# LoRA conditioning matmuls padded to the full 128×128 array, with the first-phase SBUF layout rearranged, and the expert loop's issue order retuned

A Trainium2 kernel in raw Bass, reviewed for correctness before it was run.

## The reference

~~~python
import numpy as np
import jax
import jax.numpy as jnp
def _softmax(x, axis=-1):
    return jax.nn.softmax(x, axis=axis)
def _gelu(x):
    return jax.nn.gelu(x, approximate=True)
def _silu(x):
    return jax.nn.silu(x)
def _sigmoid(x):
    return jax.nn.sigmoid(x)
def _layernorm(x, axis=-1, eps=1e-05):
    m = jnp.mean(x, axis=axis, keepdims=True)
    v = jnp.var(x, axis=axis, keepdims=True)
    return (x - m) / jnp.sqrt(v + eps)
def _scatter_add(tgt, idx, src, axis=0):
    return tgt.at[idx].add(src)
def _segment_sum(src, seg, n):
    return jax.ops.segment_sum(src, seg, n)
kernel_name = 'mk_adaln_ffn_d2_seqx_r4_a8d78d'
def setup_inputs(seed: int=0):
    np.random.seed(seed)
    _w = jnp.asarray
    def _rec_inputs():
        import jax
        import jax.numpy as jnp
        _rk = jax.random.key(seed)
        x = -7.109e-05 + 0.9999 * jax.random.normal(jax.random.fold_in(_rk, 1), (8, 512, 256), jnp.float32)
        _lenS = 512 - jax.random.randint(jax.random.fold_in(_rk, 7), (8,), 0, max(1, 512 // 4) + 1, jnp.int32)
        _lenS2 = 512 - jax.random.randint(jax.random.fold_in(_rk, 8), (8,), 0, max(1, 512 // 4) + 1, jnp.int32)
        itok_B_0_3 = jax.random.randint(jax.random.fold_in(_rk, 11), (8,), 0, 4, jnp.int32)
        itok_B_0_8 = jax.random.randint(jax.random.fold_in(_rk, 12), (8,), 0, 9, jnp.int32)
        return (x, itok_B_0_3, itok_B_0_8)
    x, itok_B_0_3, itok_B_0_8 = _rec_inputs()
    def _L0_cond_setup():
        import jax, jax.numpy as jnp
        import numpy as np
        D = 256
        RANK = 16
        ALPHA = 16.0
        SCALING = ALPHA / RANK
        N_LANG = 4
        B, S = (32, 512)
        key = jax.random.key(seed)
        k1, k2, k3, k4, k5 = jax.random.split(key, 5)
        x = jax.random.normal(k1, (B, S, D), dtype=jnp.float32)
        language_ids = jax.random.randint(k2, (B,), 0, N_LANG, dtype=jnp.int32)
        lora_A = jax.random.normal(k3, (N_LANG, RANK, D), dtype=jnp.float32) * 0.02
        lora_B = jax.random.normal(k4, (N_LANG, D, RANK), dtype=jnp.float32) * 0.02
        lang_embed = jax.random.normal(k5, (N_LANG, D), dtype=jnp.float32) * 0.02
        return {'x': x, 'language_ids': language_ids, 'lora_A': lora_A, 'lora_B': lora_B, 'lang_embed': lang_embed}
    _L0_cond_all = _L0_cond_setup()
    _L0_cond_in = {k: v for k, v in _L0_cond_all.items() if k in ('lora_A', 'lora_B', 'lang_embed')}
    del _L0_cond_all
    def _L0_ffn_setup():
        import jax, jax.numpy as jnp
        import numpy as np
        QMAX = 127.0
        def _ste_round(v):
            return v + jax.lax.stop_gradient(jnp.round(v) - v)
        def _act_fake_quant(x, clip_factor):
            scale = jax.nn.sigmoid(clip_factor) * jnp.max(jnp.abs(x)) / QMAX
            return jnp.clip(_ste_round(x / scale), -QMAX - 1.0, QMAX) * scale
        def _weight_fake_quant(w):
            scale = jnp.max(jnp.abs(w), axis=1, keepdims=True) / QMAX
            return jnp.clip(_ste_round(w / scale), -QMAX - 1.0, QMAX) * scale
        key = jax.random.key(seed)
        k1, k2, k3, k4 = jax.random.split(key, 4)
        B, S, H, I = (8, 2048, 256, 704)
        return {'x': jax.random.normal(k1, (B, S, H), dtype=jnp.float32), 'clip_x': jnp.full((1,), 4.0, dtype=jnp.float32), 'clip_down': jnp.full((1,), 4.0, dtype=jnp.float32), 'w_gate': jax.random.normal(k2, (I, H), dtype=jnp.float32) * 0.02, 'w_up': jax.random.normal(k3, (I, H), dtype=jnp.float32) * 0.02, 'w_down': jax.random.normal(k4, (H, I), dtype=jnp.float32) * 0.02}
    _L0_ffn_all = _L0_ffn_setup()
    _L0_ffn_in = {k: v for k, v in _L0_ffn_all.items() if k in ('clip_x', 'clip_down', 'w_gate', 'w_up', 'w_down')}
    del _L0_ffn_all
    def _L1_cond_setup():
        import jax, jax.numpy as jnp
        import numpy as np
        LN_EPS = 1e-05
        key = jax.random.key(seed)
        ks = jax.random.split(key, 8)
        B, S, H, A, L = (32, 512, 256, 64, 10)
        return {'hidden_states': jax.random.normal(ks[0], (B, S, H), dtype=jnp.float32), 'language_ids': jax.random.randint(ks[1], (B,), 0, L, dtype=jnp.int64), 'W1': jax.random.normal(ks[2], (L, H, A), dtype=jnp.float32) * (1.0 / np.sqrt(H)), 'b1': jnp.zeros((L, A), dtype=jnp.float32), 'W2': jax.random.normal(ks[3], (L, A, H), dtype=jnp.float32) * (1.0 / np.sqrt(A)), 'b2': jnp.zeros((L, H), dtype=jnp.float32), 'gamma': jnp.ones((L, H), dtype=jnp.float32), 'beta': jnp.zeros((L, H), dtype=jnp.float32)}
    _L1_cond_all = _L1_cond_setup()
    _L1_cond_in = {k: v for k, v in _L1_cond_all.items() if k in ('W1', 'b1', 'W2', 'b2', 'gamma', 'beta')}
    del _L1_cond_all
    def _L1_ffn_setup():
        import jax, jax.numpy as jnp
        import numpy as np
        NUM_EXPERTS_TOTAL = 9
        TOP_K = 2
        key = jax.random.key(seed)
        k0, k1, k2, k3, k4 = jax.random.split(key, 5)
        B, S, H, I = (2, 512, 256, 704)
        E = NUM_EXPERTS_TOTAL
        x = jax.random.normal(k0, (B, S, H), dtype=jnp.float32)
        Wr = jax.random.normal(k1, (H, E), dtype=jnp.float32) * 0.02
        Wg = jax.random.normal(k2, (E, H, I), dtype=jnp.float32) * 0.02
        Wu = jax.random.normal(k3, (E, H, I), dtype=jnp.float32) * 0.02
        Wd = jax.random.normal(k4, (E, I, H), dtype=jnp.float32) * 0.02
        return {'x': x, 'Wr': Wr, 'Wg': Wg, 'Wu': Wu, 'Wd': Wd}
    _L1_ffn_all = _L1_ffn_setup()
    _L1_ffn_in = {k: v for k, v in _L1_ffn_all.items() if k in ('Wr', 'Wg', 'Wu', 'Wd')}
    del _L1_ffn_all
    return {'x': x, 'itok_B_0_3': itok_B_0_3, 'itok_B_0_8': itok_B_0_8, 'L0_cond_lora_A': _L0_cond_in['lora_A'], 'L0_cond_lora_B': _L0_cond_in['lora_B'], 'L0_cond_lang_embed': _L0_cond_in['lang_embed'], 'L0_ffn_clip_x': _L0_ffn_in['clip_x'], 'L0_ffn_clip_down': _L0_ffn_in['clip_down'], 'L0_ffn_w_gate': _L0_ffn_in['w_gate'], 'L0_ffn_w_up': _L0_ffn_in['w_up'], 'L0_ffn_w_down': _L0_ffn_in['w_down'], 'L1_cond_W1': _L1_cond_in['W1'], 'L1_cond_b1': _L1_cond_in['b1'], 'L1_cond_W2': _L1_cond_in['W2'], 'L1_cond_b2': _L1_cond_in['b2'], 'L1_cond_gamma': _L1_cond_in['gamma'], 'L1_cond_beta': _L1_cond_in['beta'], 'L1_ffn_Wr': _L1_ffn_in['Wr'], 'L1_ffn_Wg': _L1_ffn_in['Wg'], 'L1_ffn_Wu': _L1_ffn_in['Wu'], 'L1_ffn_Wd': _L1_ffn_in['Wd']}
def reference(x, itok_B_0_3, itok_B_0_8, L0_cond_lora_A, L0_cond_lora_B, L0_cond_lang_embed, L0_ffn_clip_x, L0_ffn_clip_down, L0_ffn_w_gate, L0_ffn_w_up, L0_ffn_w_down, L1_cond_W1, L1_cond_b1, L1_cond_W2, L1_cond_b2, L1_cond_gamma, L1_cond_beta, L1_ffn_Wr, L1_ffn_Wg, L1_ffn_Wu, L1_ffn_Wd):
    import jax
    import jax.numpy as jnp
    def _L0_cond_ref(x, language_ids, lora_A, lora_B, lang_embed):
        import jax, jax.numpy as jnp
        import numpy as np
        D = 256
        RANK = 16
        ALPHA = 16.0
        SCALING = ALPHA / RANK
        N_LANG = 4
        B, S = (32, 512)
        A = lora_A[language_ids]
        Bm = lora_B[language_ids]
        emb = lang_embed[language_ids]
        t = jnp.einsum('bsd,brd->bsr', x, A)
        lora_out = jnp.einsum('bsr,bdr->bsd', t, Bm) * SCALING
        return lora_out + emb[:, None, :]
    def _L0_ffn_ref(x, clip_x, clip_down, w_gate, w_up, w_down):
        import jax, jax.numpy as jnp
        import numpy as np
        QMAX = 127.0
        def _ste_round(v):
            return v + jax.lax.stop_gradient(jnp.round(v) - v)
        def _act_fake_quant(x, clip_factor):
            scale = jax.nn.sigmoid(clip_factor) * jnp.max(jnp.abs(x)) / QMAX
            return jnp.clip(_ste_round(x / scale), -QMAX - 1.0, QMAX) * scale
        def _weight_fake_quant(w):
            scale = jnp.max(jnp.abs(w), axis=1, keepdims=True) / QMAX
            return jnp.clip(_ste_round(w / scale), -QMAX - 1.0, QMAX) * scale
        xq = _act_fake_quant(x, clip_x[0])
        gate = jnp.einsum('bsh,ih->bsi', xq, _weight_fake_quant(w_gate))
        up = jnp.einsum('bsh,ih->bsi', xq, _weight_fake_quant(w_up))
        h = _act_fake_quant(jax.nn.silu(gate) * up, clip_down[0])
        return jnp.einsum('bsi,hi->bsh', h, _weight_fake_quant(w_down))
    def _L1_cond_ref(hidden_states, language_ids, W1, b1, W2, b2, gamma, beta):
        import jax, jax.numpy as jnp
        import numpy as np
        LN_EPS = 1e-05
        w1 = W1[language_ids]
        w2 = W2[language_ids]
        h = jnp.einsum('bsh,bha->bsa', hidden_states, w1) + b1[language_ids][:, None, :]
        h = jax.nn.relu(h)
        adapted = jnp.einsum('bsa,bah->bsh', h, w2) + b2[language_ids][:, None, :]
        x = hidden_states + adapted
        mean = jnp.mean(x, axis=-1, keepdims=True)
        var = jnp.mean(jnp.square(x - mean), axis=-1, keepdims=True)
        normed = (x - mean) * jax.lax.rsqrt(var + LN_EPS)
        return normed * gamma[language_ids][:, None, :] + beta[language_ids][:, None, :]
    def _L1_ffn_ref(x, Wr, Wg, Wu, Wd):
        import jax, jax.numpy as jnp
        import numpy as np
        NUM_EXPERTS_TOTAL = 9
        TOP_K = 2
        B, S, H = x.shape
        E = NUM_EXPERTS_TOTAL
        T = B * S
        logits = jnp.einsum('bsh,he->bse', x, Wr)
        probs = jax.nn.softmax(logits, axis=-1)
        topk_w, topk_idx = jax.lax.top_k(probs, TOP_K)
        topk_w = topk_w / jnp.sum(topk_w, axis=-1, keepdims=True)
        xf = x.reshape(T, H)
        wf = topk_w.reshape(T, TOP_K)
        idxf = topk_idx.reshape(T, TOP_K)
        cw = jnp.zeros((T, E), dtype=x.dtype).at[jnp.arange(T)[:, None], idxf].add(wf)
        gate = jax.nn.silu(jnp.einsum('th,ehi->tei', xf, Wg))
        hidden = gate * jnp.einsum('th,ehi->tei', xf, Wu)
        out = jnp.einsum('tei,eih,te->th', hidden, Wd, cw)
        return out.reshape(B, S, H)
    x = x + _L0_ffn_ref(_L0_cond_ref(x, itok_B_0_3, L0_cond_lora_A, L0_cond_lora_B, L0_cond_lang_embed), L0_ffn_clip_x, L0_ffn_clip_down, L0_ffn_w_gate, L0_ffn_w_up, L0_ffn_w_down)
    x = x + _L1_ffn_ref(_L1_cond_ref(x, itok_B_0_8, L1_cond_W1, L1_cond_b1, L1_cond_W2, L1_cond_b2, L1_cond_gamma, L1_cond_beta), L1_ffn_Wr, L1_ffn_Wg, L1_ffn_Wu, L1_ffn_Wd)
    return x
_drawn_inputs = setup_inputs
def setup_inputs(seed=0):
    import zlib
    import numpy as np
    out = dict(_drawn_inputs(seed))
    spreads = {'L1_cond_b1': (0.0, 2.0),
     'L1_cond_b2': (0.0, 2.0),
     'L1_cond_gamma': (1.0, 0.6),
     'L1_cond_beta': (0.0, 2.0)}
    factors = {'L0_cond_lora_A': 8.0,
     'L0_cond_lora_B': 8.0,
     'L0_cond_lang_embed': 8.0,
     'L0_ffn_w_gate': 8.0,
     'L0_ffn_w_up': 8.0,
     'L0_ffn_w_down': 8.0,
     'L1_cond_W1': 27.208,
     'L1_cond_W2': 24.544,
     'L1_ffn_Wr': 23.944,
     'L1_ffn_Wg': 21.336,
     'L1_ffn_Wu': 8.0,
     'L1_ffn_Wd': 8.0}
    for name, (base, spread) in spreads.items():
        noise = np.random.default_rng([zlib.crc32(name.encode()), seed]).standard_normal(out[name].shape)
        drawn = base * np.exp(spread * noise) if base else spread * noise
        out[name] = jnp.asarray(drawn.astype(out[name].dtype))
    for name, factor in factors.items():
        out[name] = (out[name] * factor).astype(out[name].dtype)
    return out
~~~

## The kernel before

This version passed the check below.

Parts that the change does not touch are left out, as marked.

~~~python
from contextlib import ExitStack
import concourse.bass as bass
from concourse import mybir
P = 128
T = 4096
H = 256
I = 704
NB = 8
E = 9
REG = T + P
TILES = T * 2 // P + E - 1
DUMMY = E * REG
ROWS = DUMMY + P
PAY = 260
EW = 4 * I + 6 * H
MAGIC = 12582912.0
ALU = mybir.AluOpType
ACT = mybir.ActivationFunctionType
F32 = mybir.dt.float32
BF16 = mybir.dt.bfloat16
I32 = mybir.dt.int32
F16 = mybir.dt.float16
AX = mybir.AxisListType.X
AXY = mybir.AxisListType.XY
RMAX = bass.bass_isa.ReduceOp.max
CW = [P] * 5 + [I - 5 * P]
PW = [2 * I, 2 * I, 6 * H]
EXPO = 0x7F800000
SLOT = 6 * H
class Queues:
    def __init__(self, nc, ctx):
        self.nc, self.ctx = nc, ctx
        self.lists = {k: [] for k in ("pe", "act", "dve", "pool", "sp")}
        self.sems, self.count = {}, {}
        self.seen = {k: {} for k in self.lists}
    def wait(self, eng, marks):
        for name, value in marks:
            if self.seen[eng].get(name, 0) < value:
                self.seen[eng][name] = value
                s = self.sems[name]
                self.lists[eng].append(lambda e, s=s, v=value: e.wait_ge(s, v))
    def put(self, eng, name, waits, build, by=1):
        self.wait(eng, [w for w in waits if w is not None])
        if name is None:
            self.lists[eng].append(build)
            return None
        if name not in self.sems:
            self.sems[name] = self.ctx.enter_context(self.nc.semaphore("s_" + name))
            self.count[name] = 0
        self.count[name] += by
        s = self.sems[name]
        self.lists[eng].append(lambda e: build(e).then_inc(s, by))
        return (name, self.count[name])
    def dma(self, eng, name, waits, build):
        return self.put(eng, name, waits, build, 16)
def build_program(nc, x, xT, id0, id1, loraA, loraB, emb, clips, wg, wu, wd, W1, b1, W2, b2, gam, bet,
                  Wr, Wg, Wu, Wd, out):
    ctx = ExitStack()
    with ctx:
        q = Queues(nc, ctx)
        put, dma = q.put, q.dma
        Xs = nc.dram_tensor("rows", (ROWS, PAY), F32, kind="Internal").ap()
        big = ctx.enter_context(nc.sbuf_tensor("big", [P, E * EW], F32))
        small = ctx.enter_context(nc.sbuf_tensor("small", [P, 14000], F32))
        ps = ctx.enter_context(nc.psum_tensor("ps", [P, 8, 512], F32))
# ... lines 66 to 91 left out
        RB = carve(small, a, [E])
# ... lines 93 to 103 left out
        cl = carve(small, a, [2])
        sig = carve(small, a, [2])
        sc = carve(small, a, [16])
        swg = carve(small, a, [3, 6])
        rwg = carve(small, a, [3, 6])
        cs = carve(small, a, [2, 6])
        mx = carve(small, a, [NB])
        hmx = carve(small, a, [NB + 1])
        SD = carve(small, a, [H])
        wd_at = a[0]
        wdT = carve(small, a, [6, H], BF16)
        WrS = carve(small, a, [2, E])
        padT = carve(small, a, [PAY])
        wsum = carve(small, a, [27])
        wsb = carve(small, a, [28], BF16)
        wun = carve(small, a, [27])
        wunx = carve(small, a, [27])
        wsc = carve(small, a, [27])
        key = carve(small, a, [E])
        perm = carve(small, a, [E + 1])
        permI = carve(small, a, [E], I32)
        io9 = carve(small, a, [E])
        xsc = carve(small, a, [8])
        spread = carve(small, a, [P])
        common = a[0] = a[0] + -a[0] % 8
        a = [common]
        xin = carve(small, a, [2, 2, 512])
        AT = carve(small, a, [NB, 32])
        BT = carve(small, a, [NB, H])
        embS = carve(small, a, [NB, 2])
        tT = carve(small, a, [2, 512])
        xq = carve(small, a, [2, 1024], BF16)
        wgT = carve(small, a, [2, 6 * P], BF16)
        wuT = carve(small, a, [2, 6 * P], BF16)
        sgb = carve(small, a, [4, 512])
        ub = carve(small, a, [2, 512])
        dg = carve(small, a, [2, P])
        assert a[0] <= 14000, a
        a = [common]
        W1S = carve(small, a, [3, P])
        b1S = carve(small, a, [3, 1])
        W2S = carve(small, a, [3, H])
        gS = carve(small, a, [3, H])
        bS = carve(small, a, [3, H])
        a7 = [7 * EW]
        hq = carve(big, a7, [2, 6, 256], BF16)
        x1 = carve(big, a7, [3, 512])
        x1T = carve(big, a7, [2, 512])
        assert a7[0] <= 8 * EW
        xk = carve(small, a, [2, 512])
        hT1 = carve(small, a, [2, 256])
        yb = carve(small, a, [2, 512])
        st6 = carve(small, a, [2, 2, 6])
        mv = carve(small, a, [2, 2, 2])
        vpe = carve(small, a, [2, 2])
        rstd = carve(small, a, [2, 2])
        nm = carve(small, a, [2, 2])
        nb = carve(small, a, [2, 2])
        pay_at = a[0]
        pay = [carve(small, a, [4, PAY]) for _ in range(4)]
        lnT = carve(small, a, [2, 512])
        Lg, Eq, L2, pos = [carve(small, a, [4, E]) for _ in range(4)]
# ... lines 166 to 172 left out
        OH = carve(small, a, [2, 36], BF16)
# ... lines 174 to 180 left out
        GE = carve(small, a, [TILES, E])
        GA = carve(small, a, [TILES, E])
# ... lines 183 to 187 left out
        U = [carve(small, a, [TILES]) for _ in range(3)]
# ... lines 189 to 200 left out
        a[0] += -a[0] % 8
        hTE.append(carve(small, a, [11, P], F16))
        raw8 = carve(small, a, [SLOT])
        assert a[0] <= 14000, a
# ... lines 205 to 211 left out
        qd = stage[:, 0:704].bitcast(BF16).rearrange("p (c n) -> p c n", c=2)
        k0 = put("pool", "const", [], lambda e: e.memset(ident, 0.0))
        put("pool", "const", [], lambda e: e.memset(tri, 0.0))
        put("pool", "const", [], lambda e: e.memset(onesb, 1.0))
        put("pool", "const", [], lambda e: e.memset(onesf, 1.0))
        put("pool", "const", [], lambda e: e.memset(mhalf, -0.5))
        k0 = put("pool", "const", [], lambda e: e.memset(padT, 0.0))
        put("pool", "const", [k0], lambda e: e.affine_select(out=ident, in_=ident, compare_op=ALU.not_equal,
            fill=1.0, base=0, pattern=[[-1, P]], channel_multiplier=1))
        put("pool", "const", [], lambda e: e.affine_select(out=tri, in_=tri, compare_op=ALU.is_ge,
            fill=1.0, base=0, pattern=[[-1, P]], channel_multiplier=1))
        put("pool", "const", [], lambda e: e.iota(D4, [[0, 4], [-1, E]], base=E, channel_multiplier=0,
            allow_small_or_imprecise_dtypes=True))
        put("pool", "const", [], lambda e: e.iota(RB, [[REG, E]], base=0, channel_multiplier=0,
            allow_small_or_imprecise_dtypes=True))
        put("pool", "const", [], lambda e: e.iota(base, [[REG, E]], base=0, channel_multiplier=0,
            allow_small_or_imprecise_dtypes=True))
        put("pool", "const", [], lambda e: e.iota(io9, [[1, E]], base=0, channel_multiplier=0,
            allow_small_or_imprecise_dtypes=True))
        put("pool", "const", [], lambda e: e.memset(perm[:, E:E + 1], float(E)))
        put("pool", "const", [], lambda e: e.iota(io72, [[1, TILES]], base=0, channel_multiplier=0,
            allow_small_or_imprecise_dtypes=True))
        put("pool", "const", [], lambda e: e.iota(pcol, [[0, 1]], base=0, channel_multiplier=1,
            allow_small_or_imprecise_dtypes=True))
        k0 = put("pool", "const", [k0], lambda e: e.iota(padT[:, 259:260].bitcast(I32), [[0, 1]], base=T,
                 channel_multiplier=1))
        kid = put("pool", "const", [k0], lambda e: e.tensor_copy(identb, ident))
        for z in (wgT, wuT):
            kz = put("dve", "edge", [], lambda e, z=z: e.memset(z[:, :, I:6 * P], 0.0))
        put("dve", "edge", [], lambda e: e.memset(stg[64:128, 5, :], 1.0))
        kedge = put("dve", "edge", [], lambda e: e.memset(stu[64:128, 5, :], 1.0))
        hl = {}
        AHEAD = 6
        def slot_in(n):
            k, j = divmod(n, 3)
            o = 3 * EW + n * SLOT if n < AHEAD else 8 * EW + (n % 2) * SLOT
            return raw8[:, 0:PW[j]] if k == E - 1 else bigf[:, o:o + PW[j]]
        def col(v, n):
            return v[:, n:n + 1]
        def halves_out(n):
            k, j = divmod(n, 3)
            w = PW[j] // 2
            o = k * EW + j * I
            hi, lo = bigf[:, o:o + w], bigf[:, o + EW // 2:o + EW // 2 + w]
            return hi.bitcast(F16), lo.bitcast(F16)
        def half_load(n, eng="sp"):
            k, j = divmod(n, 3)
            v, nm = slot_in(n), f"hp{n}" if n < AHEAD else f"hl{n % 2 if k < E - 1 else 2}"
            def load(e):
                x_ = bass.ds(expert(e, eng, k), 1)
                if j < 2:
                    return e.dma_start(v, (Wg, Wu)[j][x_].rearrange("a p n -> p (a n)"))
                s_ = q.sems[nm]
                v3 = v.rearrange("p (c n) -> p c n", c=6)
                e.dma_start(v3[:, 0:5, :], Wd[x_, 0:640].rearrange("a (c p) n -> p (a c) n", p=P)).then_inc(s_, 16)
                e.dma_start(v3[0:64, 5, :], Wd[x_, 640:704].rearrange("a p n -> p (a n)")).then_inc(s_, 16)
                return e.dma_start(v3[64:128, 5, :], Wd[x_, 640:704].rearrange("a p n -> p (a n)"))
            if j == 2:
                if nm not in q.sems:
                    q.sems[nm] = ctx.enter_context(nc.semaphore("s_" + nm))
# ... lines 272 to 277 left out
            else:
                free = hl["lo", n - 1] if j else tk["rows"]
            hl["in", n] = dma(eng, nm, [tk["perm"], free], load)
        held = {}
        def expert(e, eng, k):
# ... lines 283 to 285 left out
        def half_sum(n, waits=()):
            m = put("act", "hsum", [hl["in", n], *waits], lambda e: e.activation(
                halves_out(n)[0], slot_in(n), ACT.Square, accum_out=col(wsum, n)))
            hl["sum", n] = put("act", "hsum", [m], lambda e: e.activation(col(wsb, n), col(wsum, n), ACT.Copy))
        def half_top(n, bank, waits=()):
            hl["top", n] = put("pe", "htopp", [hl["sum", n], hl.get(("sc", n - 1)), *waits], lambda e: e.matmul(
# ... lines 292 to 304 left out
        def half_hi(n):
            hl["hi", n] = put("act", "hhi", [hl["sc", n]], lambda e: e.activation(
                halves_out(n)[0], slot_in(n), ACT.Copy, scale=col(wsc, n)))
        def half_lo(n):
            w = PW[n % 3]
            hi, lo = halves_out(n)
            hl["lo", n] = m = put("dve", "hlo", [hl["hi", n]], lambda e: e.scalar_tensor_tensor(
                lo, slot_in(n), col(wsc, n), hi, ALU.mult, ALU.subtract))
            if n % 3 == 2:
                hl["lo", n] = put("dve", "hlo", [m], lambda e: e.tensor_copy(lo[64:128, 5 * H:6 * H], hi[64:128, 5 * H:6 * H]))
        def unscale(n):
            k, j = divmod(n, 3)
            src = col(wun if j == 2 else wunx, n)
            t0 = -(-16 * k // 3)
            hl["U", n] = put("dve", "U", [hl["sc", n], hl.get(("x", n)), hl.get(("U", n - 3)), tk["one_of"]], lambda e: e.scalar_tensor_tensor(
                U[j][:, t0:TILES], one_of[:, t0:TILES, k], src, U[j][:, t0:TILES], ALU.mult, ALU.add))
        dma("sp", "ids", [], lambda e: e.dma_start(ids[0:1, 0:8], id0))
        lid = dma("sp", "ids", [], lambda e: e.dma_start(ids[0:1, 8:16], id1))
        def load_w(name, dst, src):
            dma("sp", name, [], lambda e: e.dma_start(dst[:, 0:5, :], src[0:640].rearrange("(c p) h -> p c h", p=P)))
            return dma("sp", name, [], lambda e: e.dma_start(dst[0:64, 5, :], src[640:704]))
        lx = []
        cdone = [None] * NB
        tdone = [None] * NB
        def load_x(b, waits):
            lx.append(dma("sp", f"xin{b % 2}", waits, lambda e: e.dma_start(
                xin[:, b % 2], xT[:, :, 512 * b:512 * b + 512].rearrange("c p n -> p c n"))))
        lora = []
        def load_lora(b):
            def three(e):
                v = e.value_load(ids[0:1, b:b + 1], min_val=0, max_val=3)
                s = q.sems[f"lora{b}"]
                e.dma_start(AT[:, b:b + 1, :], loraA[bass.ds(v, 1)].rearrange("a p k -> p a k")).then_inc(s, 16)
                e.dma_start(BT[0:16, b:b + 1, :], loraB[bass.ds(v, 1)].rearrange("a r d -> r a d")).then_inc(s, 16)
                return e.dma_start(embS[:, b:b + 1, :], emb[bass.ds(v, 1)].rearrange("a p k -> p a k"))
            q.sems[f"lora{b}"] = ctx.enter_context(nc.semaphore(f"s_lora{b}"))
            q.count[f"lora{b}"] = 32
            lora.append(dma("sp", f"lora{b}", [lid], three))
        pt, pc = {}, {}
        def project(b):
            for k in range(2):
                pt[b] = put("pe", "pt", [lx[b], lora[b], tdone[b - 2] if b >= 2 else None],
                            lambda e, b=b, k=k: e.matmul(ps[0:16, b % 2, :], AT[:, b, 16 * k:16 * k + 16],
                                                         xin[:, b % 2, k, :], start=(k == 0), stop=(k == 1)))
            tdone[b] = put("act", "tT", [pt[b], pc.get(b - 2)],
                           lambda e, b=b: e.activation(tT[0:16, b % 2, :], ps[0:16, b % 2, :], ACT.Copy))
            if b + 2 < NB:
                load_x(b + 2, [pt[b]])
        load_x(0, [])
        lg = load_w("wg", stg, wg)
        load_lora(0)
        load_lora(1)
        load_x(1, [])
        lu = load_w("wu", stu, wu)
        project(0)
        load_lora(2)
        project(1)
        load_lora(3)
        ld = dma("sp", "wd", [], lambda e: e.dma_start(std, wd.rearrange("(c p) i -> p c i", p=P)))
        for b in range(4, NB):
            load_lora(b)
        dma("sp", "clip", [], lambda e: e.dma_start(cl[:, 0:1], clips[0].partition_broadcast(P)))
        lcl = dma("sp", "clip", [], lambda e: e.dma_start(cl[:, 1:2], clips[1].partition_broadcast(P)))
        def quant_w(j, st, n, qb, landed, free):
            m = put("dve", "wq", [landed, kedge], lambda e: e.tensor_reduce(swg[:, j, 0:n], st, AX, ALU.max,
                                                                            apply_absolute_value=True))
            m = put("dve", "wq", [m], lambda e: e.tensor_scalar(swg[:, j, 0:n], swg[:, j, 0:n], 1.0 / 127.0,
                                                                None, ALU.mult))
            m = put("dve", "wq", [m], lambda e: e.reciprocal(rwg[:, j, 0:n], swg[:, j, 0:n]))
            for c in range(n):
                k = put("dve", "wq", [m], lambda e, c=c: e.tensor_scalar(st[:, c, :], st[:, c, :], rwg[:, j, c:c + 1],
                                                                         MAGIC, ALU.mult, ALU.add))
            k = put("dve", "wq", [k], lambda e: e.tensor_scalar(st, st, MAGIC + 127.0, MAGIC - 128.0, ALU.min, ALU.max))
# ... lines 378 to 380 left out
        turned = {}
        kq = {}
        def quant(j):
            st, landed = ((stg, lg), (stu, lu), (std, ld))[j]
            kq[j] = quant_w(j, st, (6, 6, 2)[j], qd if j == 2 else qg, landed, turned.get(j - 1))
        def turn(j):
            for k in range(2):
                for c in range(6):
                    w = CW[c]
                    if j < 2:
                        o, i_, d = psb[k][:, P * c:P * c + w], qg[0:w, c, P * k:P * k + P], identb[0:w, 0:w]
                    else:
                        o, i_, d = psb[k][0:w, P * c:P * c + P], qd[:, k, P * c:P * c + w], identb
                    turned[j] = put("pe", "wt", [kq[j], kid, ev.get(j - 1)], lambda e, o=o, i_=i_, d=d: e.transpose(o, i_, d))
            for k in range(2):
                if j < 2:
                    dst = (wgT, wuT)[j]
                    ev[j] = put("act", "wev", [turned[j]], lambda e, k=k, dst=dst: e.activation(dst[:, k, 0:I], psb[k][:, 0:I], ACT.Copy))
                else:
                    put("act", "wev", [turned[j]], lambda e, k=k: e.activation(
                        wdT[:, 0:5, P * k:P * k + P], psb[k][:, 0:640].rearrange("p (c n) -> p c n", c=5), ACT.Copy))
                    ev[j] = put("act", "wev", [], lambda e, k=k: e.activation(
                        wdT[0:64, 5, P * k:P * k + P], psb[k][0:64, 640:768], ACT.Copy))
        def expand(b):
            for k in range(2):
                pc[b] = put("pe", "pc", [tdone[b], lora[b], cdone[b - 2] if b >= 2 else None],
                            lambda e, b=b, k=k: e.matmul(ps[:, 2 + 2 * (b % 2) + k, :],
                                                         BT[0:16, b, P * k:P * k + P], tT[0:16, b % 2, :],
                                                         start=True, stop=True))
            for k in range(2):
                cdone[b] = put("act", "cT", [pc[b], lora[b]], lambda e, b=b, k=k: e.activation(
                    cT[:, b, 512 * k:512 * k + 512], ps[:, 2 + 2 * (b % 2) + k, :], ACT.Identity,
                    bias=embS[:, b, k:k + 1]))
            return put("dve", "mx", [cdone[b]], lambda e, b=b: e.tensor_reduce(
                mx[:, b:b + 1], cT[:, b, :], AX, ALU.max, apply_absolute_value=True))
        quant(0)
        turn(0)
        quant(1)
        kmx = expand(0)
        kd = None
        for i in range(2, NB + 1):
            if i < NB:
                project(i)
            if i == 3:
                quant(2)
            kmx = expand(i - 1)
            if i <= 3:
                turn(i - 1)
            if i == 5:
                for k in range(2):
                    kdg = put("dve", "dg", [kq[2], kid], lambda e, k=k: e.tensor_scalar(dg[:, k, :], ident, swg[:, 2, k:k + 1], None, ALU.mult))
            if i == NB:
                lwr = dma("sp", "wr", [], lambda e: e.dma_start(WrS, Wr))
                lpad = dma("sp", "pad", [k0], lambda e: e.dma_start(out[T:T + P, :], padT[:, 0:H]))
                lpad = dma("sp", "pad", [k0], lambda e: e.dma_start(Xs[DUMMY:DUMMY + P, :], padT))
        ev = ev[2]
        for k in range(2):
# ... lines 438 to 452 left out
        S = 16
        first_done = [pc[NB - 1], tdone[NB - 1], cdone[NB - 1]]
        tk = {}
        def mk(kind, s):
# ... lines 457 to 459 left out
        def load_l1(b):
            def params(e):
                v = e.value_load(ids[0:1, 8 + b:9 + b], min_val=0, max_val=9)
                r, s_ = b % 3, q.sems[f"par{b % 3}"]
                e.dma_start(W1S[:, r:r + 1, :], W1[bass.ds(v, 1)].rearrange("a p k -> p a k")).then_inc(s_, 16)
                e.dma_start(b1S[0:64, r:r + 1, :], b1[bass.ds(v, 1)].rearrange("a p k -> p a k")).then_inc(s_, 16)
                e.dma_start(W2S[0:64, r:r + 1, :], W2[bass.ds(v, 1)].rearrange("a p k -> p a k")).then_inc(s_, 16)
                e.dma_start(W2S[64:65, r, :], b2[bass.ds(v, 1)]).then_inc(s_, 16)
                e.dma_start(gS[:, r, :], gam[bass.ds(v, 1)].partition_broadcast(P)).then_inc(s_, 16)
                return e.dma_start(bS[:, r, :], bet[bass.ds(v, 1)].partition_broadcast(P))
            name = f"par{b % 3}"
            if name not in q.sems:
                q.sems[name] = ctx.enter_context(nc.semaphore("s_" + name))
                q.count[name] = 0
            q.count[name] += 80
            tk["par", b] = dma("sp", name, [*(first_done if b < 3 else []), mk("beta", 2 * b - 5)], params)
        def load_xk(s):
            tk["xk", s] = dma("sp", f"xk{s % 2}", [*(first_done if s < 2 else []), mk("x1", s - 2)], lambda e: e.dma_start(
                xk[:, s % 2, :].rearrange("p (t n) -> p t n", t=2),
                x[256 * s:256 * s + 256, :].rearrange("(t p) n -> p t n", p=P)))
# ... lines 480 to 485 left out
        def quant_x(b):
            m = put("act", "xm", [kx, cdone[b]], lambda e: e.activation(cT[:, b, :], cT[:, b, :], ACT.Copy, bias=MAGIC,
                                                                       scale=sc[:, 1:2]))
            m = put("dve", "xq", [m, gu_use.get(b - 2)], lambda e: e.tensor_scalar(
# ... lines 490 to 494 left out
        n = 0
        for b in range(NB):
            for c in range(6):
                w, s = P, n % 4
                first = [kz, cdone[NB - 1], ev, ksd, tdone[NB - 1], xqd[b]]
                for j, wT in enumerate((wgT, wuT)):
                    for k in range(2):
# ... lines 502 to 506 left out
                sil[n] = put("act", "sil", [m, kcs, prod.get(n - 4)], lambda e, w=w, s=s, c=c: e.activation(
                    sgb[0:w, s, :], ps[0:w, s, :], ACT.Silu, scale=cs[0:w, 0, c:c + 1]))
                if c in (0, 2, 4):
                    freeu[n] = k = put("act", "ub", [m, kcs, prod.get(n - 4)], lambda e, s=s, c=c, n_=n // 2: e.activation(
                        ub[:, n_ % 2, :], ps[:, 4 + s, :], ACT.Copy, scale=cs[:, 1, c:c + 1]))
                    prod[n] = put("pool", "prodp", [k, sil[n]], lambda e, s=s, c=c, b=b, n_=n // 2: e.tensor_tensor(
                        hB[:, b, c, :], ub[:, n_ % 2, :], sgb[:, s, :], ALU.mult))
                    pooled = prod[n]
                else:
                    freeu[n] = prod[n] = put("dve", "prod", [sil[n], m, kedge], lambda e, w=w, s=s, c=c, b=b: e.scalar_tensor_tensor(
                        hB[0:w, b, c, :], ps[0:w, 4 + s, :], cs[0:w, 1, c:c + 1], sgb[0:w, s, :], ALU.mult, ALU.mult))
                n += 1
                if c == 1 and b + 1 < NB:
                    quant_x(b + 1)
                if b == NB - 1 and c == 4:
                    put("dve", "hmx", [prod[n - 2], pooled4], lambda e, b=b: e.tensor_reduce(
                        hmx[:, b:b + 1], hB[:, b, 0:4], AXY, ALU.max, apply_absolute_value=True))
                pooled4 = pooled
            for c0, c1, o in ((0, 6, b),) if b < NB - 1 else ((4, 6, NB),):
                khm = put("dve", "hmx", [prod[n - 1], pooled], lambda e, b=b, c0=c0, c1=c1, o=o: e.tensor_reduce(
                    hmx[:, o:o + 1], hB[:, b, c0:c1], AXY, ALU.max, apply_absolute_value=True))
        kh = scale(2, hmx, khm, 1)
        ksd = put("dve", "dg", [kh, ksd], lambda e: e.tensor_scalar(SD, SD, sc[:, 2:3], None, ALU.mult))
        l0 = [kh, gu_use[NB - 1], sil[n - 1]]
        def st_hy(s):
            v = hB[:, s // 2, :, 256 * (s % 2):256 * (s % 2) + 256]
            tk["hy", s] = put("act", "hy", [kh], lambda e: e.activation(v, v, ACT.Copy, bias=MAGIC, scale=sc[:, 3:4]))
        def st_hq(s):
            v = hB[:, s // 2, :, 256 * (s % 2):256 * (s % 2) + 256]
# ... lines 536 to 552 left out
        def st_xst(s):
            v = x1[:, s % 3, :]
            tk["xst", s] = dma("sp", f"xst{s % 3}", [tk["x1", s]], lambda e: e.dma_start(
                out[256 * s:256 * s + 256, :].rearrange("(t p) n -> p t n", p=P), v.rearrange("p (t n) -> p t n", t=2)))
        def st_px(s):
# ... lines 558 to 562 left out
        def st_x1T(s):
            tk["x1T", s] = put("act", "x1T", [mk("px", s), mk("hd", s - 2)], lambda e: e.activation(x1T[:, s % 2, :], ps[:, 2, :], ACT.Copy))
        def st_hd(s):
            b = s // 2
# ... lines 567 to 612 left out
        def scale_beta(b):
            v = bS[:, b % 3, :]
            tk["bsc", b] = put("act", "bsc", [tk["par", b], tk["xun"]], lambda e: e.activation(v, v, ACT.Copy, scale=xsc[:, 3:4]))
        def st_pl(s):
            b, r = s // 2, s % 2
# ... lines 618 to 623 left out
        def st_lnT(s):
            tk["lnT", s] = put("act", "lnT", [mk("pl", s), mk("lg", s - 2)], lambda e: e.activation(lnT[:, s % 2, :], ps[:, 5, :], ACT.Copy))
        def st_logit(s):
            b, r = s // 2, s % 2
# ... lines 628 to 702 left out
        for r, v in enumerate((gam, bet)):
            kgb = dma("sp", "gb", l0, lambda e, r=r, v=v: e.dma_start(gb[0:80, r, :], v.rearrange("a (u n) -> (a u) n", n=32)))
        m = put("dve", "xb", [kgb], lambda e: e.tensor_reduce(xsc[0:80, 0:2], gb[0:80], AX, ALU.max, apply_absolute_value=True))
        m = put("dve", "xb", [m], lambda e: e.scalar_tensor_tensor(xsc[0:80, 2:3], xsc[0:80, 0:1], 16.0, xsc[0:80, 1:2], ALU.mult, ALU.max))
# ... lines 707 to 725 left out
        for i in range(S + 8):
# ... lines 727 to 735 left out
            at(1, st_hq)
            if 0 <= rb < NB:
                (st_pos if odd else st_L)(rb)
            at(3, st_ln)
# ... lines 740 to 749 left out
            piece(1, half_hi)
            if i % 2 == 0 and 2 <= i < 2 * NB + 2:
                scale_beta(i // 2 - 1)
            at(2, st_ad)
            at(4, st_logit)
            if 0 <= rb < NB:
                (st_route2 if odd else st_route)(rb)
                if not odd:
# ... lines 758 to 764 left out
            piece(2, half_lo)
            for b in range(NB):
                for half in range(2):
                    lag = 8 + half if b < 4 else 7 + half if b < NB - 1 else 7
                    if i == 2 * b + lag:
                        st_scatter(b, half)
# ... lines 771 to 774 left out
            b = (i - 5) // 2 + 3
            if i >= 5 and i % 2 == 1 and 3 <= b < NB:
                load_l1(b)
        last = NB - 1
        cond_done = [tk["route", last], tk["lg", S - 1], tk["rk", last], tk["ex", last], tk["lnT", S - 1],
                     tk["beta", S - 1], tk["ad", S - 1]]
# ... lines 781 to 813 left out
        for e_ in range(E):
            def padded(e, e_=e_):
                v = e.value_load(baseI[0:1, e_:e_ + 1], min_val=0, max_val=DUMMY - P)
                return e.dma_start(Xs[bass.ds(v, P), :], padT)
            lpads.append(dma(("sp", "act")[e_ % 2], f"pad{e_ % 2}", [mI], padded))
        put("dve", "tu", [m], lambda e: e.tensor_scalar(one_of[:, :, 0:1], GE[:, :, 0:1], -1.0, 1.0, ALU.mult, ALU.add))
        m = tt("tu", [], one_of[:, :, 1:E - 1], GE[:, :, 0:E - 2], GE[:, :, 1:E - 1], ALU.subtract)
# ... lines 821 to 833 left out
        def load_rows(t):
            def rows(e):
                v = e.value_load(rowI[0:1, t:t + 1], min_val=0, max_val=DUMMY)
                return e.dma_start(xs[t % 5], Xs[bass.ds(v, P), :])
            tk["xs", t] = dma("sp", f"xs{t % 5}", [tab_row, *rows_ready, mk("xlo", t - 5), mk("wc", t - 5)], rows)
        def x_hi(t):
            tk["xhi", t] = put("act", "xhi", [mk("xs", t), mk("xp", t - 2)], lambda e: e.activation(
                xh[t % 2][:, 0, :], xs[t % 5][:, 0:H], ACT.Copy))
        def x_lo(t):
            tk["xlo", t] = put("dve", "xlo", [mk("xhi", t), mk("xp", t - 2)], lambda e: e.tensor_tensor(
                xh[t % 2][:, 1, :], xs[t % 5][:, 0:H], xh[t % 2][:, 0, :], ALU.subtract))
# ... lines 845 to 855 left out
        def proj(t, j, free):
# ... lines 857 to 860 left out
            for h in range(2):
                for n, (k, xp, wp) in enumerate([(k, *c) for k in range(2) for c in ((0, 0), (0, 1), (1, 0))]):
                    m = put("pe", ("gate", "up")[j], [tk["xsT", t], free, *converted(t, j)], lambda e, h=h, k=k, xp=xp, wp=wp, n=n: e.matmul(
                        ps[:, 2 * j + h, 0:352], xsT[t % 2][:, 2 * xp + k, :],
                        bigh[:, bass.ds(off[t] + wp * EW + (2 * j + k) * I + 352 * h, 352)], start=(n == 0), stop=(n == 5)))
            tk[("gate", "up")[j], t] = m
        def unscaled(t, j):
# ... lines 868 to 878 left out
        def h_scale(t):
            c = hc[t % 4]
            tk["hsc2", t] = pow2("hsc2", [mk("ha", t), mk("w", t - 4)], c[:, 0:1], c[:, 1:2], c[:, 2:3])
        def h_hi(t):
            tk["hhi", t] = put("act", "hhi2", [mk("hsc2", t)], lambda e: e.activation(
                hh[t % 3][:, 0:I], hid[t % 2], ACT.Copy, scale=hc[t % 4][:, 2:3]))
        def h_lo(t):
            for o, a_, b_ in ((I, 5 * P, I), (6 * P, 0, 5 * P)):
# ... lines 887 to 889 left out
        def turn_hid(t):
            tk["hT", t] = dma("sp", f"hT{t % 3}", [tk["hhi", t], tk["hlo", t], mk("dn", t - 3), mg], lambda e: e.dma_start_transpose(
                out=hTE[t % 3], in_=hh[t % 3]))
        def down(t):
            terms = [(P, 5, 1, 5)] + [(P, *x) for c in range(5) for x in ((c, 0, c), (c, 1, c), (6 + c, 0, c))] + [(64, 5, 0, 5)]
            for n, (w, hc_, wp, c) in enumerate(terms):
                tk["dn", t] = put("pe", "dn", [tk["hT", t], mk("yw", t - 1), *converted(t, 2)], lambda e, n=n, w=w, hc_=hc_, wp=wp, c=c: e.matmul(
                    ps[:, 7, 0:H], hTE[t % 3][0:w, hc_, :], bigh[0:w, bass.ds(off[t] + wp * EW + 4 * I + H * c, H)],
                    start=(n == 0), stop=(n == len(terms) - 1)))
        def side(t):
# ... lines 900 to 909 left out
        def finish(t):
            tk["yw", t] = put("dve", "yw", [mk("w", t), tk["dn", t], mk("add", t - 3), *unscaled(t, 2)], lambda e: e.tensor_scalar(
                yw[t % 3], ps[:, 7, 0:H], wt[t % 9][:, 3:4], U[2][:, t:t + 1], ALU.mult, ALU.mult))
            if t:
                put("pool", None, [mf, mk("add", t - 2)], lambda e: after_turn(e, t))
            tk["add", t] = dma("pool", f"add{t % 2}", [tk["yw", t], *out_ready], lambda e: e.indirect_dma_start(
                out=out[:, :], out_offset=bass.IndirectOffsetOnAxis(ap=tok[t % 9], axis=0),
                in_=yw[t % 3], in_offset=None, compute_op=ALU.add))
        def after_turn(e, t):
            name, value = tk["add", t - 1]
            v = e.value_load(turnI[0:1, t:t + 1], min_val=0, max_val=E + 1)
            with e.If_ne(e.to_reg(v), 0):
                e.wait_ge(q.sems[name], value)
        for t in range(5):
            load_rows(t)
        for t in range(2):
            side(t)
            x_hi(t)
            x_lo(t)
            if t == 0:
                turn_rows(0)
                evac_rows(0)
        begin = {n: 2 * (n - AHEAD) for n in range(AHEAD, 3 * E - 3)}
        begin.update({3 * E - 3: 36, 3 * E - 2: 39, 3 * E - 1: 42})
        half_load(3 * E - 3, "act")
        for t in range(TILES + 3):
            def on(lag, f):
                if 0 <= t - lag < TILES:
                    f(t - lag)
            def piece(lag, f, *more):
                for n in [n for n, at_ in begin.items() if at_ == t - lag]:
                    f(n, *more)
            on(-2, x_hi)
            on(1, times)
            on(1, h_bound)
            on(-2, x_lo)
            on(1, h_scale)
            on(0, lambda t: proj(t, 0, mk("sg", t - 1)))
            on(0, silu)
            on(1, h_hi)
            piece(1, half_top, 5)
            on(-1, turn_rows)
            on(-1, evac_rows)
            on(1, h_lo)
            on(3, weigh)
            on(3, down)
            on(3, finish)
            on(-2, side)
            piece(1, half_scale, 5)
            piece(1, half_hi)
            piece(1, unscale)
            piece(0, half_sum, [hl["lo", AHEAD - 1]])
            piece(2, half_lo)
            on(0, lambda t: proj(t, 1, mk("hid", t - 1)))
            on(-5, load_rows)
            on(1, turn_hid)
            piece(2, lambda n: half_load(n + 2, "act") if n + 2 < 3 * E - 3 else None)
            piece(2, lambda n: half_load(n + 1, "act") if 3 * E - 3 <= n < 3 * E - 1 else None)
        q.wait("sp", [tk["add", TILES - 1], tk["add", TILES - 2], *out_ready])
        block = ctx.enter_context(nc.Block())
        @block.sync
        def _(e):
            for f in q.lists["sp"]:
                f(e)
        @block.tensor
        def _(e):
            for f in q.lists["pe"]:
                f(e)
        @block.scalar
        def _(e):
# ... lines 980 to 989 left out
def kernel(x, itok_B_0_3, itok_B_0_8, L0_cond_lora_A, L0_cond_lora_B, L0_cond_lang_embed, L0_ffn_clip_x,
# ... lines 991 to 1002 left out
    ins = {
# ... lines 1004 to 1006 left out
        "id1": np.asarray(itok_B_0_8).reshape(1, 8),
        "loraA": split(np.swapaxes(np.asarray(L0_cond_lora_A), 1, 2), 2),
        "loraB": np.swapaxes(np.asarray(L0_cond_lora_B), 1, 2),
        "emb": split(np.asarray(L0_cond_lang_embed).reshape(4, 256, 1), 2),
# ... lines 1011 to 1028 left out
    for name, a in ins.items():
        a = np.ascontiguousarray(a)
        arrays["in_" + name] = a
        aps[name] = nc.dram_tensor("in_" + name, a.shape, mb.dt.from_np(a.dtype), kind="ExternalInput").ap()
    out = nc.dram_tensor("out_0", (4096 + 128, 256), mb.dt.float32, kind="ExternalOutput").ap()
# ... lines 1034 to 1038 left out
~~~

## The change

The rank-16 LoRA projection and expansion are widened to full 128-row, 128-column matmuls. `AT` and `BT` are zeroed once and only their live rank-16 parts are loaded, so the extra rows and columns contribute exact zeros. The larger `AT` is paid for by letting `sgb`, the SiLU buffer of the first FFN, reuse its columns once the projections are over. In the expert loop, `h_hi` moves ahead of the next gate projection and SiLU, and `x_hi` and `x_lo` move later, so that the hidden-state chain gets ScalarE and VectorE earlier.

~~~diff
--- before.py
+++ after.py
@@ -127,16 +127,17 @@
         spread = carve(small, a, [P])
         common = a[0] = a[0] + -a[0] % 8
         a = [common]
         xin = carve(small, a, [2, 2, 512])
-        AT = carve(small, a, [NB, 32])
+        at_ = [a[0]]
+        AT = carve(small, a, [NB, 2, P])
         BT = carve(small, a, [NB, H])
         embS = carve(small, a, [NB, 2])
         tT = carve(small, a, [2, 512])
         xq = carve(small, a, [2, 1024], BF16)
         wgT = carve(small, a, [2, 6 * P], BF16)
         wuT = carve(small, a, [2, 6 * P], BF16)
-        sgb = carve(small, a, [4, 512])
+        sgb = carve(small, at_, [4, 512])
         ub = carve(small, a, [2, 512])
         dg = carve(small, a, [2, P])
         assert a[0] <= 14000, a
         a = [common]
@@ -235,8 +236,10 @@
             allow_small_or_imprecise_dtypes=True))
         k0 = put("pool", "const", [k0], lambda e: e.iota(padT[:, 259:260].bitcast(I32), [[0, 1]], base=T,
                  channel_multiplier=1))
         kid = put("pool", "const", [k0], lambda e: e.tensor_copy(identb, ident))
+        klora = put("dve", "zero", [], lambda e: e.memset(AT, 0.0))
+        kzero = put("pool", "zeros", [], lambda e: e.memset(BT, 0.0))
         for z in (wgT, wuT):
             kz = put("dve", "edge", [], lambda e, z=z: e.memset(z[:, :, I:6 * P], 0.0))
         put("dve", "edge", [], lambda e: e.memset(stg[64:128, 5, :], 1.0))
         kedge = put("dve", "edge", [], lambda e: e.memset(stu[64:128, 5, :], 1.0))
@@ -333,22 +336,22 @@
         def load_lora(b):
             def three(e):
                 v = e.value_load(ids[0:1, b:b + 1], min_val=0, max_val=3)
                 s = q.sems[f"lora{b}"]
-                e.dma_start(AT[:, b:b + 1, :], loraA[bass.ds(v, 1)].rearrange("a p k -> p a k")).then_inc(s, 16)
+                e.dma_start(AT[:, b, :, 0:16], loraA[bass.ds(v, 1)].rearrange("a p (k r) -> p (a k) r", k=2)).then_inc(s, 16)
                 e.dma_start(BT[0:16, b:b + 1, :], loraB[bass.ds(v, 1)].rearrange("a r d -> r a d")).then_inc(s, 16)
                 return e.dma_start(embS[:, b:b + 1, :], emb[bass.ds(v, 1)].rearrange("a p k -> p a k"))
             q.sems[f"lora{b}"] = ctx.enter_context(nc.semaphore(f"s_lora{b}"))
             q.count[f"lora{b}"] = 32
-            lora.append(dma("sp", f"lora{b}", [lid], three))
+            lora.append(dma("sp", f"lora{b}", [lid, klora, kzero], three))
         pt, pc = {}, {}
         def project(b):
             for k in range(2):
                 pt[b] = put("pe", "pt", [lx[b], lora[b], tdone[b - 2] if b >= 2 else None],
-                            lambda e, b=b, k=k: e.matmul(ps[0:16, b % 2, :], AT[:, b, 16 * k:16 * k + 16],
+                            lambda e, b=b, k=k: e.matmul(ps[:, b % 2, :], AT[:, b, k, :],
                                                          xin[:, b % 2, k, :], start=(k == 0), stop=(k == 1)))
             tdone[b] = put("act", "tT", [pt[b], pc.get(b - 2)],
-                           lambda e, b=b: e.activation(tT[0:16, b % 2, :], ps[0:16, b % 2, :], ACT.Copy))
+                           lambda e, b=b: e.activation(tT[:, b % 2, :], ps[:, b % 2, :], ACT.Copy))
             if b + 2 < NB:
                 load_x(b + 2, [pt[b]])
         load_x(0, [])
         lg = load_w("wg", stg, wg)
@@ -404,9 +407,9 @@
         def expand(b):
             for k in range(2):
                 pc[b] = put("pe", "pc", [tdone[b], lora[b], cdone[b - 2] if b >= 2 else None],
                             lambda e, b=b, k=k: e.matmul(ps[:, 2 + 2 * (b % 2) + k, :],
-                                                         BT[0:16, b, P * k:P * k + P], tT[0:16, b % 2, :],
+                                                         BT[:, b, P * k:P * k + P], tT[:, b % 2, :],
                                                          start=True, stop=True))
             for k in range(2):
                 cdone[b] = put("act", "cT", [pc[b], lora[b]], lambda e, b=b, k=k: e.activation(
                     cT[:, b, 512 * k:512 * k + 512], ps[:, 2 + 2 * (b % 2) + k, :], ACT.Identity,
@@ -938,18 +941,18 @@
                     f(t - lag)
             def piece(lag, f, *more):
                 for n in [n for n, at_ in begin.items() if at_ == t - lag]:
                     f(n, *more)
-            on(-2, x_hi)
             on(1, times)
             on(1, h_bound)
-            on(-2, x_lo)
+            on(-2, x_hi)
             on(1, h_scale)
+            on(1, h_hi)
             on(0, lambda t: proj(t, 0, mk("sg", t - 1)))
             on(0, silu)
-            on(1, h_hi)
             piece(1, half_top, 5)
             on(-1, turn_rows)
+            on(-2, x_lo)
             on(-1, evac_rows)
             on(1, h_lo)
             on(3, weigh)
             on(3, down)
~~~

## The check

The check is the build for the chip, then a run in the instruction-level simulator with its race detector on. The run must end, and the outputs must be finite and agree with the reference within bounds. The ways it can end:

A. it passes
B. a data race: two accesses to the same memory (SBUF, PSUM or DRAM) that nothing orders, a PSUM bank conflict among them
C. a semaphore race: a wait that different increments can meet, or an increment or clear that is not ordered with a wait and can change what the wait sees
D. deadlock or hang: instructions wait on each other for ever, whether the build finds the cycle, the simulator stops, or the run times out
E. NaN or inf turns up in an output or on the way
F. wrong values: finite, but they differ from the reference by more than the check allows
G. a read of memory that was never written or still holds another tile's data, or an access out of bounds
H. the build refuses the kernel: no space, an operand or instruction that the hardware rules do not allow, or a check of the builder such as low-precision accumulation
I. the chip stops the program with an error

## The review, before the run

**First-phase layout, offsets from `common` in fp32 columns.** Before: `xin` 0–2048, `AT` 2048–2304, `BT` 2304–4352, and `sgb` 7952–10000. After: `AT` and `sgb` both 2048–4096, `BT` 4096–6144, `embS` to 6160, `tT` to 7184, `xq` to 8208, `wgT` to 8976, `wuT` to 9744, `ub` to 10768, `dg` to 11024. The total shrinks from 11280, so the 14000 assert holds.

**`sgb` over `AT`.** `AT` is last read by `project(7)`. `tdone[b]` on ScalarE waits `pt[b]`, and the FFN matmuls' `first` list holds `tdone[NB-1]`. `sil[n]` waits on those matmuls. This pair is ordered.

**`sgb` over the second phase's buffers: least trust.** The second layout restarts at `common`: `W1S` 0–384, `b1S` to 387, `W2S` to 1155, `gS` to 1923, `bS` 1923–2691, `xk` 2691–3715. All of `xk` and all of `bS` above 2048 now lie inside `sgb`.

The first loads into them are gated by `*(first_done if b < 3 else [])` and `*(first_done if s < 2 else [])`. `first_done` is `[pc[NB-1], tdone[NB-1], cdone[NB-1]]`, the end of the LoRA phase. That was exact for the old layout, where everything up to 3715 covered only `xin`, `AT` and `BT`. It does not include the last FFN reads of `sgb`; those are covered by `l0` through `kh`.

Both loaders are defined before the FFN loop. The later loop only loads `3 <= b < NB`. The calls for the first three parameter sets and two `xk` tiles are not shown, but the gap right after `load_xk` fits them, and a `first_done` wait makes sense only for a prefetch under the FFN.

With that order, SP may start the DMAs into `bS` and `xk` once `cdone[7]` is reached. Over 48 FFN trips, ScalarE writes `sgb[0:w, s, :]` and Pool and VectorE read it. Slot 0 of `sgb` is 2048–2560 and meets `bS` rows 0 to 2; slots 1 to 3 meet `bS` row 2 and `xk`. No semaphore orders either direction. If the calls came after the `gb` loads on SP, the `l0` wait there would order these DMAs; nothing shown places them there.

**Zero fill.** The DVE memset of `AT` and the Pool memset of `BT` precede the LoRA DMAs through `[lid, klora, kzero]`. PE waits on `lora[b]`, so the zeros are ordered transitively. Pool reaches its memset with no cross-engine wait.

**LoRA counts.** Each `lora{b}` still receives 32 + 16 = 48 and is waited at 48.

**Shapes.** The destination `AT[:, b, :, 0:16]` is [128, 2, 16], as is the source after `(a k) r`. The size-one `a` merge is already used for `Wd`. `ps[:, b % 2, :]` and `tT` are now written on all 128 partitions before they are read. The added products are exact zeros.

**PSUM.** Projection stays in banks 0 and 1, expansion in 2 to 5. `tdone[b-2]` and `cdone[b-2]` still free them.

**`h_hi(t-1)` before `silu(t)`.** It rewrites `hh[(t-1)%3]`, last read by the transpose of t-4. The old indirect order through `gate[t]` is gone. By its role `times(t-1)` needs `up[t-1]`; PE issues that after `down(t-4)`, which waits `hT[t-4]`. The chain through `ha` and `hsc2` then still orders it.

**`x_hi`, `x_lo`.** Both wait `xp[t]` explicitly, registered one trip earlier. `turn_rows(t+1)` needs `xlo[t+1]`, also from the trip before.

**Deadlock.** VectorE issues `h_scale(t-1)` before `x_lo(t+2)`, and ScalarE issues `x_hi(t+2)` before `h_hi(t-1)`. No cycle appears.

**Build.** Two more semaphores are used, and alignment stays at multiples of 8 columns.

Chances: A 10%, B 82%, C 1%, D 1%, E 1%, F 2%, G 1%, H 1%, I 1%.

Forecast: B

## The result

The version failed with a data race.

~~~text
RaceCondition: Single-core race (core 0)
WRITE(small) without proper synchronization with prior op WRITE(small) that updates s_par0 to 96, but this WRITE only waited on s_par0 >= 0. The prior op is SDMA packets on HWDGE queue of SP (qSPDynamicHW) engines 0,1,2,3,4,5,6,7,8,9,10,11,12,13,14,15 (#49 on engine 0).
Prior Instruction I-271 :  SP DMACopy out=[dt.float32@small_set+4563:[[14000, 128], [1, 256]], R64[SP_bcreg0_lo:SP_bcreg0_hi]] in=[dt.float32@in_bet_set:R[SP_tmp_267][[0, 128], [1, 256]], R64[SP_bcreg0_lo:SP_bcreg0_hi]] queue=qSPDynamicHW mode=Copy oob_is_err=True cce_op=AluOpType.bypass single_packet=False ant_dge_precooked=True  update:S[s_par0]+=16
Current Instruction I-19764 : ACT Activation wait:S[s_cs]>=2 out=[dt.float32@small_set+4688:[[14000, 128], [1, 512]]] in=[dt.float32@ps_set:[[4096, 128], [1, 512]], 0, dt.float32@small_set+1011:[[14000, 128], [1, 1]], 0] func=ActivationFunctionType.Silu  update:S[s_sil]++1
~~~

## The repair

A later version passed the same check. Against the failing version:

~~~diff
--- before.py
+++ after.py
@@ -122,23 +122,23 @@
         key = carve(small, a, [E])
         perm = carve(small, a, [E + 1])
         permI = carve(small, a, [E], I32)
         io9 = carve(small, a, [E])
         xsc = carve(small, a, [8])
         spread = carve(small, a, [P])
         common = a[0] = a[0] + -a[0] % 8
         a = [common]
         xin = carve(small, a, [2, 2, 512])
-        at_ = [a[0]]
-        AT = carve(small, a, [NB, 2, P])
         BT = carve(small, a, [NB, H])
         embS = carve(small, a, [NB, 2])
         tT = carve(small, a, [2, 512])
+        at_ = [a[0]]
+        AT = carve(small, a, [NB, 2, P])
         xq = carve(small, a, [2, 1024], BF16)
         wgT = carve(small, a, [2, 6 * P], BF16)
         wuT = carve(small, a, [2, 6 * P], BF16)
         sgb = carve(small, at_, [4, 512])
         ub = carve(small, a, [2, 512])
         dg = carve(small, a, [2, P])
         assert a[0] <= 14000, a
         a = [common]
         W1S = carve(small, a, [3, P])
~~~

## Which parts matter

Each of these was run through the same check:

- only the part of the repair at lines 136 to 136 (from `xq = carve(small, a, [2, 1024], BF16)`) of the failing version: was refused by the build ("IndexError: slice (Some(13664), Some(14432), None) for dimension 1 is out of range [0, 14000] for [128, 14000] /   line 1040, in kernel: build_program(nc, out=out, **aps) /   line 140, in build_program: wuT = carve(small, a, [2, 6 * P], BF16)")

## Why

**The fault.** The change lets `sgb` share columns with the enlarged `AT`:

`at_ = [a[0]]`, `AT = carve(small, a, [NB, 2, P])`, `sgb = carve(small, at_, [4, 512])`.

`at_` is taken right after `xin`, so `sgb` starts 2048 columns past `common`. It then lies under buffers of the second layout that SP fills early.

**The arithmetic.** The second layout restarts at `common`: `W1S` 0–384, `b1S` to 387, `W2S` to 1155, `gS` to 1923, `bS` 1923–2691, `xk` 2691–3715. The tool puts the beta load at 4563, and 4563 − 1923 gives `common` = 2640. So `sgb` starts at 2640 + 2048 = 4688, which is the SiLU's output address in the message.

Row 0 of `bS` is 4563–4819 and slot 0 of `sgb` is 4688–5200. They share 131 columns, 4688–4819.

**Which trips.** `load_l1` issues six DMAs, each adding 16 to its semaphore. `s_par0` reaches 96 at the end of the first use, which is b = 0; b = 3 would end at 192. The flagged DMA is the sixth, the `bet` load into `bS[:, r, :]`.

The SiLU writes slot 0, so n is a multiple of 4. `Queues.wait` drops a mark the engine has already seen, so a wait `s_cs >= 2` enters the ScalarE list only once. That makes it the first trip, n = 0.

**The missing order.** The load waits only for `*(first_done if b < 3 else [])`, since `mk("beta", 2 * b - 5)` has a negative index at b = 0. `first_done` is `[pc[NB - 1], tdone[NB - 1], cdone[NB - 1]]`, the end of the LoRA phase, before the FFN uses `sgb`. The SiLU waits for its matmul, `kcs` and `prod.get(n - 4)`, none of which concerns `s_par0`. The message says the same: the write "only waited on s_par0 >= 0".

In the older layout `sgb` began at 7952 from `common`. The columns the prefetch fills, up to 3715, held only `xin`, `AT` and `BT`, all finished by `first_done`.

**The repair.** It moves `at_` and `AT` behind `tT`. From `common` the order becomes `xin` 0–2048, `BT` to 4096, `embS` to 4112, `tT` to 5136, and `AT` with `sgb` 5136–7184.

The prefetched buffers end at 3715 and now cover only `xin` and `BT`, whose last readers `first_done` covers. At its new place `sgb` overlaps `yb`, the statistics buffers `st6` to `nb`, and `pay` of the second layout, and the passing run accepts that. This is a cure: the conflicting columns are disjoint, and no wait or check was weakened.

**The run of a part.** The insertion alone carves `AT` twice, adding 2048 columns. `wuT` then falls at 11024 + 2640 = 13664 to 14432, exactly the refused slice. That run shows the removal is needed for space and says nothing about the race. The removal alone was not run; it would leave `at_` and `AT` undefined in this block. The two hunks are one move.

**Unrelated lines.** The zero fills, the 128-wide matmuls, `klora` and `kzero`, and the new order of `x_hi`, `x_lo` and `h_hi` all stay in the passing version.

**Not settled.** The message reports one pair. Whether rows 1 and 2 of `bS`, or `xk`, raced in practice is not shown, and neither are the values the failing version would have given. Gating the first loads on `l0` instead might also order the accesses, at the price of the prefetch; not run.

## On a chip

Yes, by the code: if the beta load lands first, the SiLU overwrites 131 of batch 0's 256 beta columns, and if it lands between the SiLU's write and the product's read, beta values enter the FFN's hidden state. The Trainium skill's page "DMA: Bandwidth & Descriptors" says DMA engines do not wait on semaphores themselves and any wait is made by the issuing sequencer, so only the waits that SP makes at or before this load, `first_done` among them, could hold it back, and none of those shown covers the FFN's use of `sgb`. No run on a chip is shown.

## The review in hindsight

The review was right in both letter and mechanism. The deciding step was to lay out the second phase again from `common` and hold it against the new place of `sgb`: "All of `xk` and all of `bS` above 2048 now lie inside `sgb`."

It then asked what `first_done` really covers, "the end of the LoRA phase. That was exact for the old layout", and so saw that an unchanged wait list had become too weak when a buffer moved. Its prediction that slot 0 meets `bS` rows 0 to 2 contains the very pair the tool reported.

The calls of the first parameter loads were not printed. The review inferred an early prefetch from the fact that a `first_done` wait is useful only there, and it named a placement that would have ordered these loads. The message confirms the inference.

It also cleared the zero fill, the `lora{b}` counts, the PSUM banks and the new order in the expert loop. All of these remain in the version that passed.

## What to carry to other kernels

When a change moves or aliases a buffer in a hand-laid arena, recompute the column ranges of every layout that shares the arena, including later phases that restart at the same base. For each new overlap, find the early writers, prefetch DMAs above all, and check that their wait list covers the last use of the buffer now underneath. A wait list such as `first_done` is known to be right only for the layouts it was checked against, so a move can break it without touching it. Placing the alias where no prefetched buffer lies takes away the overlap with the prefetch without adding a wait; the overlaps at the new place need the same check.
